# A change to a kernel

A Trainium2 kernel in raw Bass. Each change is traced through the code before it is run; then its result is given, and at the end why.

## The inputs

The reference program's inputs, by name, type and shape:

~~~text
x: float32 [16, 256, 128]
ctx_768: float32 [16, 64, 96]
mask_1x1xSxS2_bk0: bool [1, 1, 256, 64]
g_xattn: float32 [4]
g_ffn: float32 [4]
L0_xattn_Wq: float32 [128, 512]
L0_xattn_Wk: float32 [96, 512]
L0_xattn_Wv: float32 [96, 512]
L0_xattn_Wo: float32 [512, 128]
L0_xattn_bo: float32 [128]
L0_ffn_gate_w: float32 [8, 128]
L0_ffn_down_w: float32 [8, 64, 128]
L0_ffn_down_b: float32 [8, 64]
L0_ffn_up_w: float32 [8, 128, 64]
L0_ffn_up_b: float32 [8, 128]
L1_xattn_wq: float32 [128, 128]
L1_xattn_bq: float32 [128]
L1_xattn_wk: float32 [96, 128]
L1_xattn_bk: float32 [128]
L1_xattn_wv: float32 [96, 128]
L1_xattn_bv: float32 [128]
L1_xattn_wo: float32 [128, 128]
L1_xattn_bo: float32 [128]
L1_ffn_router_w: float32 [128, 8]
L1_ffn_router_b: float32 [8]
L1_ffn_we_gate: float32 [8, 128, 128]
L1_ffn_we_up: float32 [8, 128, 128]
L1_ffn_we_down: float32 [8, 128, 128]
L2_xattn_Wq: float32 [128, 1024]
L2_xattn_Wk: float32 [96, 1024]
L2_xattn_Wv: float32 [96, 1024]
L2_xattn_Wo: float32 [1024, 128]
L2_xattn_bo: float32 [128]
L2_ffn_gate_w: float32 [8, 128]
L2_ffn_gate_bias: float32 [8]
L2_ffn_w1: float32 [8, 128, 128]
L2_ffn_w3: float32 [8, 128, 128]
L2_ffn_w2: float32 [8, 128, 128]
L2_ffn_sw1: float32 [256, 128]
L2_ffn_sw3: float32 [256, 128]
L2_ffn_sw2: float32 [128, 256]
L3_xattn_ln_gamma: float32 [128]
L3_xattn_ln_beta: float32 [128]
L3_xattn_Wq: float32 [128, 1024]
L3_xattn_Wkv: float32 [96, 2048]
L3_xattn_Wo: float32 [1024, 128]
L3_xattn_bo: float32 [128]
L3_ffn_clip_x: float32 [1]
L3_ffn_clip_down: float32 [1]
L3_ffn_w_gate: float32 [352, 128]
L3_ffn_w_up: float32 [352, 128]
L3_ffn_w_down: float32 [128, 352]
~~~

## The kernel

This version passes the check below. Parts that the changes do not touch are left out, as marked.

~~~python
from contextlib import ExitStack
import concourse.bass as bass
from concourse import mybir
F32 = mybir.dt.float32
BF16 = mybir.dt.bfloat16
U8 = mybir.dt.uint8
ALU = mybir.AluOpType
ACT = mybir.ActivationFunctionType
AX = mybir.AxisListType
ds = bass.ds
P = 128
BATCHES = 16
SEQ = 256
D = 128
KEYS = 64
DC = 96
TILES = BATCHES * SEQ // P
BANK = 512
GROUPS = TILES // 4
# ... lines 20 to 25 left out
class Layer:
    def __init__(self, l, H, dh, K, before):
        self.l, self.H, self.dh, self.K, self.scale = l, H, dh, K, dh ** -0.5
        self.C = H // 2
        self.halves = H * KEYS // BANK
        self.wchunks = H * dh // P
        self.tile0 = TILES * l
        self.half0 = TILES * sum(b.halves for b in before)
        self.fill0 = BATCHES * sum(b.halves for b in before)
        self.prep0 = sum(b.wchunks for b in before)
        self.mn0 = sum(b.H // 8 for b in before)
# ... lines 37 to 43 stand in the diff
        self.small_loaded = sem("small_loaded")
        self.mask_loaded = sem("mask_loaded")
        self.ctx_loaded = sem("ctx_loaded")
# ... lines 47 to 51 left out
        self.consts_made = sem("consts_made")
# ... lines 53 to 78 left out
        self.scores_done = sem("scores_done")
# ... lines 80 to 87 left out
        self.out_done = sem("out_done")
# ... lines 89 to 98 left out
        self.g_done = sem("g_done")
        self.g_evac = sem("g_evac")
        self.v_done = sem("v_done")
        self.v_evac = sem("v_evac")
# ... lines 103 to 111 left out
        self.up0_done = sem("up0_done")
        self.act0_done = sem("act0_done")
        self.gated0_done = sem("gated0_done")
# ... lines 115 to 121 stand in the diff
        self.gates_made = sem("gates_made")
        self.w2_done = sem("w2_done")
        self.w2_evac = sem("w2_evac")
# ... lines 125 to 147 left out
        self.y_mul = sem("y_mul")
        self.y_done = sem("y_done")
        self.out_stored0 = sem("out_stored0")
# ... lines 151 to 164 stand in the diff
    if not isinstance(n, int) or n >= 0:
        eng.wait_ge(sem, n + 1)
def flamingo_program(nc, io):
    with ExitStack() as ctx:
        def sb(name, shape, dt=F32):
            return ctx.enter_context(nc.sbuf_tensor(name, shape, dt))
        def ps(name, shape, dt=F32):
            return ctx.enter_context(nc.psum_tensor(name, shape, dt))
        def sem(name):
            return ctx.enter_context(nc.semaphore(name))
        S = [ps("S0", [P, 1024]), ps("S1", [P, 1024])]
        PT = ps("PT", [P, 1024])
        GV = ps("GV", [P, BANK])
        OX = ps("OX", [P, BANK])
        x = sb("x", [P, TILES, D])
        xnT = sb("xnT", [P, TILES * P])
        ctxT = sb("ctxT", [P, BATCHES * KEYS])
# ... lines 182 to 195 stand in the diff
        ident = sb("ident", [P, P])
        ident_bf = sb("ident_bf", [P, P], BF16)
        ones = sb("ones", [P, P])
# ... lines 199 to 205 stand in the diff
        add_row = sb("add_row", [P, D])
        ln_g = sb("ln_g", [P, 1])
        ln_b = sb("ln_b", [P, 1])
        bq_in = sb("bq_in", [P, 1])
        hmask = sb("hmask", [P, 16])
# ... lines 211 to 218 stand in the diff
        mask_in = sb("mask_in", [P, 2, KEYS], U8)
        mask_f = sb("mask_f", [P, 2, KEYS])
        mask_add = sb("mask_add", [P, 2, KEYS], BF16)
# ... lines 222 to 226 left out
        xT = sb("xT", [P, 2, P])
# ... lines 228 to 238 left out
        h0 = arena[:, 0:4096].rearrange("p (a j t) -> p a j t", a=2, j=4)
# ... lines 240 to 248 left out
        pooled = sb("pooled", [P, BATCHES])
        sel_e = sb("sel_e", [8, 4, P])
        w0T = sb("w0T", [8, BATCHES])
        w0col = sb("w0col", [P, 4, BATCHES])
        w0bias = arena[0:8, 4096:6144].rearrange("p (b d) -> p b d", b=BATCHES)
        rev = sb("rev", [P, 8])
        lg = sb("lg", [P, TILES, 8])
        ra = sb("ra", [P, TILES, 8])
        rb = sb("rb", [P, TILES, 8])
        oh1 = sb("oh1", [P, TILES, 8])
        oh2 = sb("oh2", [P, TILES, 8])
        m1 = sb("m1", [P, TILES])
        m2 = sb("m2", [P, TILES])
        r1 = sb("r1", [P, TILES])
        r2 = sb("r2", [P, TILES])
        gate = sb("gate", [P, TILES, 10])
# ... lines 265 to 268 left out
        silu = arena[:, 0:1024].rearrange("p (a t) -> p a t", a=2)
        hid = arena[:, 1024:2048].rearrange("p (a t) -> p a t", a=2)
# ... lines 271 to 296 left out
        def _(sp):
            def load(dst, src, sm):
                sp.dma_start(dst, src).then_inc(sm, 16)
# ... lines 300 to 314 left out
            def attention_weights(a):
# ... lines 316 to 320 left out
                sp.dma_start(wq_in[:, 0:w], io[f"L{l}_xattn_{nm[0]}"]).then_inc(s.attn_w_loaded, 16)
                if l == 3:
                    sp.dma_start(wk_in[0:DC, 0:w], io["L3_xattn_Wkv"][:, 0:w]).then_inc(s.attn_w_loaded, 16)
                    sp.dma_start(wv_in[0:DC, 0:w], io["L3_xattn_Wkv"][:, w:2 * w]).then_inc(s.attn_w_loaded, 16)
                else:
                    sp.dma_start(wk_in[0:DC, 0:w], io[f"L{l}_xattn_{nm[1]}"]).then_inc(s.attn_w_loaded, 16)
                    sp.dma_start(wv_in[0:DC, 0:w], io[f"L{l}_xattn_{nm[2]}"]).then_inc(s.attn_w_loaded, 16)
                sp.dma_start(wo_in[:, 0:w].rearrange("p (c n) -> p c n", n=D),
                             io[f"L{l}_xattn_{nm[3]}"].rearrange("(c p) n -> p c n", p=P)).then_inc(s.attn_w_loaded, 16)
                if l == 1:
                    sp.dma_start(wk_in[DC:DC + 1, 0:P], io["L1_xattn_bk"].rearrange("(a n) -> a n", a=1)).then_inc(s.attn_w_loaded, 16)
                    sp.dma_start(wv_in[DC:DC + 1, 0:P], io["L1_xattn_bv"].rearrange("(a n) -> a n", a=1)).then_inc(s.attn_w_loaded, 16)
# ... lines 333 to 361 left out
        def _(pool):
            pool.memset(ident[:, :], 0.0).then_inc(s.consts_made, 1)
            pool.memset(ones[:, :], 1.0).then_inc(s.consts_made, 1)
# ... lines 365 to 371 stand in the diff
            pool.memset(sel_e[:, :, :], 1.0).then_inc(s.consts_made, 1)
            pool.memset(bsplit[:, :], 0.0).then_inc(s.consts_made, 1)
# ... lines 374 to 380 stand in the diff
                               pattern=[[-8, 16]], channel_multiplier=1).then_inc(s.consts2, 1)
            pool.affine_select(out=sel_e[:, :, :], in_=sel_e[:, :, :], compare_op=ALU.is_ge, fill=0.0, base=0,
                               pattern=[[P, 4], [1, P]], channel_multiplier=-64).then_inc(s.consts2, 1)
# ... lines 384 to 393 left out
            pool.wait_ge(s.consts2, 8)
            pool.affine_select(out=rowmask[:, :], in_=rowmask[:, :], compare_op=ALU.not_equal, fill=1.0, base=-64,
                               pattern=[[-1, 16]], channel_multiplier=1).then_inc(s.consts2, 1)
# ... lines 397 to 403 stand in the diff
                        j = r
                        done(pool, s.mv_done, a.tile0 + n)
                        pool.tensor_tensor(rstd[:, j, 0:1], mv[:, j, 1:2], eps[:, :], ALU.add).then_inc(s.rstd_step, 1)
                        pool.wait_ge(s.rstd_step, steps_of_layer + per * n + 1)
                        if a.l != 3:
                            pool.tensor_tensor(rstd[:, j, 1:2], rstd[:, j, 0:1], neg_half[:, :], ALU.pow).then_inc(s.rstd_done, 1)
                        else:
                            pool.tensor_tensor(rstd[:, j, 2:3], rstd[:, j, 0:1], neg_half[:, :], ALU.pow).then_inc(s.rstd_step, 1)
                            pool.wait_ge(s.rstd_step, steps_of_layer + per * n + 2)
                            pool.tensor_tensor(rstd[:, j, 3:4], mv[:, j, 1:2], rstd[:, j, 2:3], ALU.mult).then_inc(s.rstd_step, 1)
                            pool.wait_ge(s.rstd_step, steps_of_layer + per * n + 3)
                            pool.tensor_tensor(rstd[:, j, 3:4], rstd[:, j, 3:4], rstd[:, j, 2:3], ALU.mult).then_inc(s.rstd_step, 1)
                            pool.wait_ge(s.rstd_step, steps_of_layer + per * n + 4)
                            pool.tensor_tensor(rstd[:, j, 3:4], rstd[:, j, 3:4], eps[:, :], ALU.add).then_inc(s.rstd_step, 1)
                            pool.wait_ge(s.rstd_step, steps_of_layer + per * n + 5)
                            pool.tensor_tensor(rstd[:, j, 3:4], rstd[:, j, 3:4], neg_half[:, :], ALU.pow).then_inc(s.rstd_step, 1)
                            pool.wait_ge(s.rstd_step, steps_of_layer + per * n + 6)
                            pool.tensor_tensor(rstd[:, j, 1:2], rstd[:, j, 2:3], rstd[:, j, 3:4], ALU.mult).then_inc(s.rstd_done, 1)
                    n, q = t - 1, (r + 3) % 4
                    if is_tile(n):
                        done(pool, s.mv2_done, a.tile0 + n)
                        pool.tensor_tensor(rstd2[:, q, 0:1], mv2[:, q, 1:2], eps[:, :], ALU.add).then_inc(s.rstd2_step, 1)
                        pool.wait_ge(s.rstd2_step, a.tile0 + n + 1)
                        pool.tensor_tensor(rstd2[:, q, 1:2], rstd2[:, q, 0:1], neg_half[:, :], ALU.pow).then_inc(s.rstd2_done, 1)
                    n = t + 1
                    if is_tile(n):
                        done(pool, s.zinv_done, a.tile0 + n)
# ... lines 431 to 437 stand in the diff
                        pool.tensor_copy(ctx_b[0:DC + 1, par, :], ctxT[0:DC + 1, ds(b * KEYS, KEYS)]).then_inc(s.ctx_b_done, 1)
                        if a.l == 1:
                            done(pool, s.scores_done, a.tile0 + 2 * b - 3)
                            src = bsplit[0:96, ds(b * KEYS, KEYS)].unsqueeze(1).to_broadcast([96, 16, KEYS])
                            msk = rowmask[0:96, :].unsqueeze(2).to_broadcast([96, 16, KEYS])
                            pool.tensor_tensor(bdiag[0:96, par, :].rearrange("p (h k) -> p h k", h=16), src, msk,
                                               ALU.mult).then_inc(s.bdiag_done, 1)
                steps(pool, step)
            pool.wait_ge(s.consts2, 9)
            pool.wait_ge(s.ctxT_evac, 2)
# ... lines 448 to 459 stand in the diff
                pool.partition_all_reduce(gmax[:, n:n + 1], amax1[:, n:n + 1], P, bass.bass_isa.ReduceOp.max).then_inc(s.gmax_done, 1)
        @block.scalar
        def _(act):
            act.wait_ge(s.small_loaded, SMALL)
            act.activation(tg[:, :], gates_in[:, :], ACT.Tanh).then_inc(s.tg_made, 1)
            act.activation(sig[:, :], clip_in[:, :], ACT.Exp, scale=-1.0).then_inc(s.sig_exp, 1)
            for q in range(2):
                act.wait_ge(s.ctxT_done, q + 1)
                act.activation(ctxT[0:DC, BANK * q:BANK * q + BANK], S[0][0:DC, BANK * q:BANK * q + BANK], ACT.Copy).then_inc(s.ctxT_evac, 1)
            def prep(a):
                K = a.K
                for c in range(a.wchunks):
                    n = a.prep0 + c
                    act.wait_ge(s.wt_done, n + 1)
                    act.activation(wT[:, c, 0:P], S[0][:, BANK * (c % 2):BANK * (c % 2) + P], ACT.Copy)
                    act.activation(wT[:, c, P:P + 2 * K], S[0][:, BANK * (c % 2) + P:BANK * (c % 2) + P + 2 * K],
                                   ACT.Copy).then_inc(s.wt_evac, 1)
                if a.l == 1:
                    act.wait_ge(s.wb_done, 1)
                    act.activation(wb[0:K, :], GV[0:K, 0:16], ACT.Copy, scale=a.scale).then_inc(s.wb_evac, 1)
                    for q in range(2):
                        act.wait_ge(s.brow_done, q + 1)
                        act.activation(brow[0:16, BANK * q:BANK * q + BANK], S[0][0:16, BANK * q:BANK * q + BANK], ACT.Copy).then_inc(s.brow_evac, 1)
                for q in range(a.H // 8):
                    act.wait_ge(s.mn_done, a.mn0 + q + 1)
                    mv8 = M[0:K, 8 * q:8 * q + 8, :].rearrange("p (c e) d -> p e c d", e=2)
                    for e in range(2):
                        ins = act.activation(mv8[:, e, :, :], PT[0:K, BANK * e:BANK * e + BANK].rearrange("p (c d) -> p c d", d=D),
# ... lines 488 to 494 stand in the diff
                        pr = probs[:, (r + 1) % 4, 0:a.H * KEYS]
                        act.activation(pr, pr, ACT.Exp).then_inc(s.exp_done, 1)
                    n = t + 3
                    if is_tile(n):
                        done(act, s.xT_done, a.tile0 + n)
                        if is_tile(t - 3):
                            done(act, s.xT2_done, a.tile0 + t - 3)
                        done(act, s.scores_done, a.tile0 + n - 2)
                        dst = xT[:, (r + 3) % 2, :]
                        if a.l == 3:
                            act.activation(dst, OX[:, 0:P], ACT.Identity, scale=ln_g[:, :], bias=ln_b[:, :]).then_inc(s.xT_evac, 1)
                        else:
                            act.activation(dst, OX[:, 0:P], ACT.Copy).then_inc(s.xT_evac, 1)
                    n = t - 3
                    if is_tile(n):
                        done(act, s.xT2_done, a.tile0 + n)
# ... lines 511 to 527 stand in the diff
                        for k in range(a.halves):
                            done(act, s.turned, a.half0 + a.halves * n + k)
                            done(act, s.out_done, a.tile0 + n - 2)
                            act.activation(pT[:, r % 2, BANK * k:BANK * k + BANK], PT[:, BANK * k:BANK * k + BANK],
                                           ACT.Copy).then_inc(s.turned_evac, 1)
                    if a.halves == 2:
                        filled(1)
                steps(act, step)
            prep(ATTN[0])
            attention(ATTN[0])
            for q in range(2):
                act.wait_ge(s.w0_done, q + 1)
                act.activation(w0[:, 4 * q:4 * q + 4, :].rearrange("p j n -> p (j n)"), S[0][:, BANK * q:BANK * q + BANK], ACT.Copy).then_inc(s.w0_evac, 1)
            act.wait_ge(s.gwT_done, 1)
            act.activation(gw_db[:, :], GV[:, 0:20], ACT.Copy).then_inc(s.gwT_evac, 1)
            act.wait_ge(s.f0_logits, 1)
            act.activation(lg[0:16, 0, :], OX[0:16, 0:8], ACT.Copy, scale=1.0 / SEQ).then_inc(s.f0_lg, 1)
            act.wait_ge(s.route_step, ROUTE["exp0_ready"])
            act.activation(ra[0:16, 0, :], lg[0:16, 1, :], ACT.Exp).then_inc(s.f0_exp, 1)
            act.wait_ge(s.f0_router_T, 1)
            act.activation(w0T[:, :], OX[0:8, 0:BATCHES], ACT.Copy).then_inc(s.f0_T_evac, 1)
            act.wait_ge(s.f0_cols, 1)
            act.activation(w0col[:, :, :].rearrange("p j b -> p (j b)"), GV[:, 0:64], ACT.Copy).then_inc(s.f0_T_evac, 1)
# ... lines 551 to 560 left out
            with act.Fori(1, 4) as i:
                gelu(2 * i, 0)
                gelu(2 * i + 1, 1)
            def moe(l):
# ... lines 565 to 570 left out
                    one(K0 + e, e)
                with act.Fori(1, GROUPS) as g:
                    for e in range(E):
# ... lines 574 to 579 stand in the diff
            for q in range(8):
                act.wait_ge(s.w2_done, q + 1)
# ... lines 582 to 587 stand in the diff
            for q in range(3):
                act.wait_ge(s.q_done, q + 1)
                act.activation(wq3[:, q, :, :].rearrange("p c n -> p (c n)"), S[q % 2][:, 0:384], ACT.Copy).then_inc(s.q_evac, 1)
            act.wait_ge(s.q3_rs, 1)
            act.activation(row_scale[:, :], GV[:, 0:D], ACT.Copy).then_inc(s.q_evac, 1)
            act.wait_ge(s.q3_step, Q3["x_scale"])
            def gate3(g):
                act.activation(xnT[:, ds(g * BANK, BANK)], xnT[:, ds(g * BANK, BANK)], ACT.Identity,
# ... lines 596 to 605 left out
            with act.Fori(1, GROUPS - 1) as g:
# ... lines 607 to 610 left out
            with act.Fori(0, GROUPS) as g:
                hv = hid3[:, :, ds(g * BANK, BANK)]
                act.activation(hv, hv, ACT.Identity, scale=sx[:, 3:4], bias=magic[:, :]).then_inc(s.h_scaled, 1)
        @block.vector
        def _(dve):
# ... lines 616 to 621 left out
            dve.memset(ctxT[DC:P, :], 1.0).then_inc(s.ctx_ones, 1)
# ... lines 623 to 630 left out
            def prep(a):
                K = a.K
                if a.l == 1:
# ... lines 634 to 636 left out
                    for n in range(2):
                        dve.tensor_tensor(kvm[:, n, :, :], wT[:, 0, P + K * n:P + K * n + K].unsqueeze(1).to_broadcast([P, 16, K]),
                                          hmask[:, :].unsqueeze(2).to_broadcast([P, 16, K]), ALU.mult).then_inc(s.kvm_made, 1)
                    dve.tensor_scalar(bqm[:, :], hmask[:, :], bq_in[:, :], None, ALU.mult).then_inc(s.bq_made, 1)
                    dve.wait_ge(s.brow_evac, 2)
                    bstep(dve.tensor_copy(bsplit[0:16, :], brow[0:16, :]))
                    bstep(dve.tensor_tensor(bres[0:16, :], brow[0:16, :], bsplit[0:16, :], ALU.subtract))
                    bstep(dve.tensor_copy(brow[0:16, :].bitcast(BF16)[:, 0:1024], bres[0:16, :]))
                    bstep(dve.tensor_tensor(bres[0:16, :], bres[0:16, :], brow[0:16, :].bitcast(BF16)[:, 0:1024], ALU.subtract))
                    bstep(dve.tensor_copy(bsplit[32:48, :], brow[0:16, :].bitcast(BF16)[:, 0:1024]))
                    bstep(dve.tensor_copy(bsplit[64:80, :], bres[0:16, :]))
# ... lines 648 to 650 left out
                for q in range(a.H // 8):
                    dve.wait_ge(s.mn_done, a.mn0 + q + 1)
                    nv8 = N[0:K, 8 * q:8 * q + 8, :].rearrange("p (c e) d -> p e c d", e=2)
                    for e in range(2):
                        ins = dve.tensor_scalar(nv8[:, e, :, :], S[1][0:K, BANK * e:BANK * e + BANK].rearrange("p (c d) -> p c d", d=D),
                                                tg[0:K, a.l:a.l + 1], None, ALU.mult)
# ... lines 657 to 664 left out
                    dve.tensor_copy(row, bias).then_inc(s.add_row_made, 1)
            def attention(a):
                H = a.H
# ... lines 668 to 674 stand in the diff
                        if a.l == 3:
                            dve.scalar_tensor_tensor(out=xt, in0=OX[:, 2 * P:3 * P], scalar=mask_row[:, (r + 1) % 2:(r + 1) % 2 + 1], in1=xt,
                                                     op0=ALU.add, op1=ALU.add).then_inc(s.x_done, 1)
# ... lines 678 to 681 left out
                    if is_tile(t - 1):
                        dve.wait_ge(s.x_done, a.tile0 + t)
                    if is_tile(t - 2):
                        T, q = a.tile0 + t - 2, (r + 2) % 4
# ... lines 686 to 691 left out
                    if is_tile(t + 4):
                        dve.wait_ge(s.stats_done, a.tile0 + t + 5)
                    if is_tile(t - 1):
                        dve.wait_ge(s.stats2_done, a.tile0 + t)
                    n = t + 2
                    if is_tile(n):
                        T, p, j = a.tile0 + n, r % 2, (r + 2) % 4
                        sc = S[p][:, 0:W].rearrange("p (h k) -> p h k", h=H)
                        dve.wait_ge(s.scores_done, T + 1)
# ... lines 701 to 705 left out
                    if is_tile(n):
                        dve.wait_ge(s.max_done, T + 1)
                        done(dve, s.turned, a.half0 + a.halves * (n - 4) + a.halves - 1)
                        dve.tensor_tensor(probs[:, j, 0:W].rearrange("p (h k) -> p h k", h=H), sc,
                                          nmax[:, p, 0:H].unsqueeze(2).to_broadcast([P, H, KEYS]), ALU.add).then_inc(s.sub_done, 1)
                    n = t + 1
                    if is_tile(n):
                        T, p, j = a.tile0 + n, (r + 1) % 2, (r + 1) % 4
# ... lines 714 to 720 left out
                    if is_tile(n):
                        T = a.tile0 + n
# ... lines 723 to 726 left out
                steps(dve, step)
            route_count = [0]
            route = link(s.route_step, route_count)
# ... lines 730 to 743 left out
            def at(name):
                assert ROUTE[name] == route_count[0], (name, route_count[0])
# ... lines 746 to 748 left out
            dve.wait_ge(s.xT2_evac, TILES)
            route(dve.tensor_reduce(pooled[:, :], xnT[:, :].rearrange("p (b t) -> p b t", b=BATCHES), AX.X, ALU.add))
            at("pooled")
            dve.wait_ge(s.f0_lg, 1)
            L, E0, G0, Z0 = lg[0:16, 0:1, :], lg[0:16, 1:2, :], ra[0:16, 0:1, :], lg[0:16, 2:3, :]
# ... lines 754 to 759 left out
            route(dve.tensor_reduce(u(r1), G0, AX.X, ALU.add))
            route(dve.reciprocal(u(r2), u(r1)))
            route(dve.tensor_tensor(Z0, G0, bc0(r2), ALU.mult))
            top2(1, 16, Z0, rb[0:16, 0:1, :], rb[0:16, 1:2, :], oh1[0:16, 0:1, :], oh2[0:16, 0:1, :], u(m1), u(m2), u(r1))
            route(dve.tensor_tensor(u(r1), u(m1), u(m2), ALU.add))
            route(dve.tensor_scalar(u(r1), u(r1), 1e-8, None, ALU.add))
            route(dve.reciprocal(u(r2), u(r1)))
            route(dve.tensor_tensor(oh1[0:16, 0:1, :], oh1[0:16, 0:1, :], oh2[0:16, 0:1, :], ALU.add))
            route(dve.tensor_tensor(Z0, Z0, oh1[0:16, 0:1, :], ALU.mult))
            route(dve.tensor_scalar(Z0, Z0, u(r2), tg[0:16, 4:5], ALU.mult, ALU.mult))
# ... lines 770 to 772 left out
            dve.tensor_tensor(w0bias[:, :, :], upb_in[:, :].unsqueeze(1).to_broadcast([8, BATCHES, D]),
                              w0T[:, :].unsqueeze(2).to_broadcast([8, BATCHES, D]), ALU.mult).then_inc(s.gates_made, 1)
            dve.wait_ge(s.f0_T_evac, 2)
            def scale0(g, r):
                for j in range(4):
                    done(dve, s.act0_done, 4 * g + j)
                    for q in range(2):
                        hv = h0[:, r, j, 256 * q:256 * q + 256]
                        ins = dve.tensor_scalar(hv, hv, w0col[:, j, ds(2 * g + q, 1)], None, ALU.mult)
                    ins.then_inc(s.gated0_done, 1)
            def add0(g, r):
                done(dve, s.down0_done, g)
                xg = x[:, ds(4 * g, 4), :].rearrange("p t d -> p (t d)")
# ... lines 786 to 789 left out
            with dve.Fori(1, 4) as i:
# ... lines 791 to 798 left out
            def bct(v):
                return v.unsqueeze(2).to_broadcast([P, TILES, 8])
            def moe(l):
# ... lines 802 to 807 left out
                def gather(k, g, e):
                    done(dve, s.down_done, k)
                    done(dve, s.acc_done, k - 1)
                    for q in range(4):
                        xt = x[:, ds(4 * g + q, 1), :].rearrange("p a d -> p (a d)")
                        ins = dve.scalar_tensor_tensor(
                            out=xt, in0=PT[:, BANK * (e % 2) + P * q:BANK * (e % 2) + P * q + P],
                            scalar=gate[:, ds(4 * g + q, 1), e:e + 1].rearrange("p a b -> p (a b)"), in1=xt,
# ... lines 816 to 821 left out
                with dve.Fori(1, GROUPS - 1) as g:
# ... lines 823 to 831 left out
            dve.wait_ge(s.router_done, 1)
            route(dve.tensor_tensor(lg[:, :, :], GV[:, 0:256].rearrange("p (t e) -> p t e", e=8),
                                    router_b[:, :].unsqueeze(1).to_broadcast([P, TILES, 8]), ALU.add))
# ... lines 835 to 841 stand in the diff
            route(dve.tensor_tensor(ra[:, :, :], oh1[:, :, :], bct(m1[:, :]), ALU.mult))
            route(dve.tensor_tensor(rb[:, :, :], oh2[:, :, :], bct(m2[:, :]), ALU.mult))
            route(dve.tensor_tensor(ra[:, :, :], ra[:, :, :], rb[:, :, :], ALU.add))
            route(dve.tensor_scalar(gate[:, :, 0:8], ra[:, :, :], tg[:, 5:6], None, ALU.mult))
            moe(1)
            prep(ATTN[2])
            attention(ATTN[2])
            dve.wait_ge(s.router_done, 2)
            route(dve.tensor_copy(lg[:, :, :], GV[:, 0:256].rearrange("p (t e) -> p t e", e=8)))
# ... lines 851 to 857 stand in the diff
            route(dve.tensor_tensor(lg[:, :, :], gate[:, :, 0:8], gbias[:, :].unsqueeze(1).to_broadcast([P, TILES, 8]), ALU.add))
            top2(TILES, P, lg[:, :, :], ra[:, :, :], rb[:, :, :], oh1[:, :, :], oh2[:, :, :], m1[:, :], m2[:, :], r1[:, :])
            route(dve.tensor_tensor(oh1[:, :, :], oh1[:, :, :], oh2[:, :, :], ALU.add))
            route(dve.tensor_tensor(oh2[:, :, :], gate[:, :, 0:8], oh1[:, :, :], ALU.mult))
            route(dve.tensor_scalar(gate[:, :, 0:8], oh2[:, :, :], tg[:, 6:7], None, ALU.mult))
            route(dve.tensor_copy(gate[:, :, 8:10], tg[:, 6:7].unsqueeze(1).to_broadcast([P, TILES, 2])))
# ... lines 864 to 888 left out
            dve.wait_ge(s.xT2_evac, 4 * TILES)
# ... lines 890 to 895 left out
            def clamp(g):
                xg = xnT[:, ds(g * BANK, BANK)]
# ... lines 898 to 900 left out
                dve.tensor_scalar(xq[:, ds(g, 1), :].rearrange("p a t -> p (a t)"), xg, -MAGIC, None, ALU.add).then_inc(s.xq_made, 1)
            def hidden(g):
                for c in range(3):
                    done(dve, s.silu3_done, 3 * g + c)
                    src = S[1][:, BANK * c:BANK * c + BANK] if c < 2 else PT[:, BANK:2 * BANK]
                    dve.scalar_tensor_tensor(out=hid3[:, c, ds(g * BANK, BANK)], in0=src, scalar=gscale[:, 3 + c:4 + c],
                                             in1=silu3[:, c, :], op0=ALU.mult, op1=ALU.mult).then_inc(s.h3_done, 1)
                done(dve, s.h3_done, 3 * g + 2)
                dve.tensor_reduce(amax[:, ds(g, 1)], hid3[:, :, ds(g * BANK, BANK)], AX.XY, ALU.max, apply_absolute_value=True).then_inc(s.q3_step, 1)
# ... lines 910 to 912 left out
            with dve.Fori(1, GROUPS - 1) as g:
# ... lines 914 to 925 left out
            def round_h(g, r):
                hv = hid3[:, :, ds(g * BANK, BANK)]
# ... lines 928 to 932 left out
            def add3(g, r):
                done(dve, s.down3_done, g)
                if not isinstance(g, int) or g >= 2:
# ... lines 936 to 939 left out
                dve.tensor_tensor(y[:, r, :, :], y[:, r, :, :], x[:, ds(4 * g, 4), :], ALU.add).then_inc(s.y_done, 1)
# ... lines 941 to 944 left out
            with dve.Fori(1, 4) as i:
# ... lines 946 to 949 left out
        def _(pe):
            def mm(out, lhsT, rhs, start=True, stop=True):
                return pe.matmul(out, lhsT, rhs, start=start, stop=stop)
# ... lines 953 to 958 left out
            def prep(a):
                K = a.K
# ... lines 961 to 963 left out
                for c in range(a.wchunks):
# ... lines 965 to 967 left out
                    pe.transpose(S[0][:, o:o + P], wq_in[:, c * P:c * P + P], ident[:, :])
                    pe.transpose(S[0][:, o + P:o + P + K], wk_in[0:K, c * P:c * P + P], ident[0:K, 0:K])
                    pe.transpose(S[0][:, o + P + K:o + P + 2 * K], wv_in[0:K, c * P:c * P + P], ident[0:K, 0:K]).then_inc(s.wt_done, 1)
                pe.wait_ge(s.wt_evac, a.prep0 + a.wchunks)
                if a.l == 1:
                    pe.wait_ge(s.bq_made, 1)
                    mm(GV[0:K, 0:16], wT[:, 0, P:P + K], bqm[:, :]).then_inc(s.wb_done, 1)
                    pe.wait_ge(s.wb_evac, 1)
                    for q in range(2):
                        mm(S[0][0:16, BANK * q:BANK * q + BANK], wb[0:K, :], ctxT[0:K, BANK * q:BANK * q + BANK]).then_inc(s.brow_done, 1)
                    pe.wait_ge(s.kvm_made, 2)
                for q in range(a.H // 8):
# ... lines 980 to 982 left out
                    for h in range(8 * q, 8 * q + 8):
                        o = BANK * (h % 2) + P * (h // 2 % 4)
                        if a.l == 1:
                            mm(PT[0:K, o:o + P], kvm[:, 0, h, :], wT[:, 0, 0:P])
                            ins = mm(S[1][0:K, o:o + P], kvm[:, 1, h, :], wo_in[:, 0:P])
                        else:
                            c, p0 = h // 2, 64 * (h % 2)
                            rows = slice(p0, p0 + 64)
                            mm(PT[0:K, o:o + P], wT[rows, c, P:P + K], wT[rows, c, 0:P])
                            ins = mm(S[1][0:K, o:o + P], wT[rows, c, P + K:P + 2 * K], wo_in[rows, c * P:c * P + P])
# ... lines 993 to 1012 stand in the diff
                                ins = mm(o.rearrange("p (h k) -> p h k", h=8), ident_bf[:, :],
                                         mask_add[:, p, :].unsqueeze(1).to_broadcast([P, 8, KEYS]), start=False)
                        ins.then_inc(s.scores_done, 1)
                    n = t + 3
                    if is_tile(n):
                        pe.wait_ge(s.xn_done, a.tile0 + n + 1)
                        done(pe, s.x_done, a.tile0 + t - 1)
                        if isinstance(t, int) and t < 1:
                            done(pe, s.xT_evac, a.tile0 + n - 1)
                        pe.transpose(OX[:, 0:P], xn[:, (r + 3) % 2, :], ident[:, :]).then_inc(s.xT_done, 1)
                    n = t - 3
                    if is_tile(n):
                        pe.wait_ge(s.xn2_done, a.tile0 + n + 1)
                        if not is_tile(t + 3):
                            done(pe, s.x_done, a.tile0 + min(t - 1, TILES - 1))
                            done(pe, s.xT2_evac, a.tile0 + t - 4)
# ... lines 1029 to 1054 stand in the diff
                            for e in range(2):
                                ins = mm(GV[64 * e:64 * e + 64, :].rearrange("p (c d) -> p c d", d=D), ctx_b[0:DC + 1, par, :], rhs[:, e, :, :])
                            ins.then_inc(s.v_done, 1)
                    fill(0)
                    n = t
                    if is_tile(n):
                        pe.wait_ge(s.probs_done, a.tile0 + n + 1)
                        for k in range(a.halves):
                            done(pe, s.turned_evac, a.half0 + a.halves * (n - 1) + k)
                            for c in range(4):
                                o = BANK * k + P * c
                                ins = pe.transpose(PT[:, o:o + P], probs[:, r, o:o + P], ident[:, :])
                            ins.then_inc(s.turned, 1)
# ... lines 1068 to 1074 stand in the diff
                        if is_tile(t - 3):
                            pe.wait_ge(s.xT2_evac, a.tile0 + t - 2)
                        for c in range(a.C):
                            if c % 4 == 0:
                                done(pe, s.turned_evac, a.half0 + a.halves * n + c // 4)
                            ins = mm(OX[:, 2 * P:3 * P], pT[:, r % 2, P * c:P * c + P], V[:, (r // 2) % 2, P * c:P * c + P],
                                     start=(c == 0), stop=(c == a.C - 1))
                        ins.then_inc(s.out_done, 1)
                steps(pe, step)
# ... lines 1084 to 1089 left out
            pe.wait_ge(s.xT2_evac, TILES)
# ... lines 1091 to 1097 left out
            for n in range(2):
                ins = pe.transpose(GV[:, 8 * n:8 * n + 8], gw_in[:, n, :], ident[0:8, 0:8])
            pe.transpose(GV[:, 16:20], db_in[:, :], ident[0:4, 0:4]).then_inc(s.gwT_done, 1)
            pe.wait_ge(s.gwT_evac, 1)
            pe.wait_ge(s.route_step, ROUTE["pooled"])
            mm(OX[0:16, 0:8], pooled[:, :], gwT[:, 0, :]).then_inc(s.f0_logits, 1)
            pe.wait_ge(s.route_step, ROUTE["gates0"])
            pe.transpose(OX[0:8, 0:BATCHES], lg[0:16, 2, :], ident[0:16, 0:16]).then_inc(s.f0_router_T, 1)
            pe.wait_ge(s.f0_T_evac, 1)
            for j in range(4):
                ins = mm(GV[:, 16 * j:16 * j + 16], sel_e[:, j, :], w0T[:, :])
# ... lines 1109 to 1111 left out
            def up0(g):
                for j in range(4):
                    done(pe, s.act0_done, 4 * (g - 1) + j)
                    mm(S[j // 2][:, BANK * (j % 2):BANK * (j % 2) + BANK], w0[:, j, :],
                       xnT[:, ds(g * BANK, BANK)]).then_inc(s.up0_done, 1)
            def down0(g, r):
                done(pe, s.gated0_done, 4 * g + 3)
                done(pe, s.x0_done, g - 2)
                for q in range(4):
                    o = PT[:, BANK * r + P * q:BANK * r + P * q + P]
                    for j in range(4):
                        mm(o, h0[:, r, j, P * q:P * q + P], w0[:, 4 + j, :], start=(j == 0), stop=False)
                    ins = mm(o, ones[0:8, :], w0bias[:, ds(2 * g + q // 2, 1), :].rearrange("p a d -> p (a d)"), start=False)
# ... lines 1125 to 1132 left out
            with pe.Fori(2, 4) as i:
# ... lines 1134 to 1139 left out
            def moe(l, w):
                E, K0 = ffn_tiles[l], k0[l]
                def gate_up(k, g, e):
                    done(pe, s.silu_done, k - 2)
                    mm(S[0][:, BANK * (e % 2):BANK * (e % 2) + BANK], w[:, 0, e, :], xnT[:, ds(g * BANK, BANK)])
                    done(pe, s.hid_done, k - 2)
                    mm(S[1][:, BANK * (e % 2):BANK * (e % 2) + BANK], w[:, 1, e, :], xnT[:, ds(g * BANK, BANK)]).then_inc(s.gu_done, 1)
                def down(k, e):
                    done(pe, s.hid_done, k)
                    done(pe, s.acc_done, k - 2)
                    for q in range(4):
                        o = BANK * (e % 2) + P * q
                        ins = mm(PT[:, o:o + P], hid[:, e % 2, P * q:P * q + P], w[:, 2, e, :])
# ... lines 1153 to 1157 left out
                with pe.Fori(1, GROUPS - 1) as g:
# ... lines 1159 to 1166 left out
            def router(w, tiles):
                pe.wait_ge(s.xT2_evac, tiles)
                for t in range(TILES):
# ... lines 1170 to 1204 left out
            mm(GV[:, 0:D], ones[:, :], row_d[:, :]).then_inc(s.q3_rs, 1)
            pe.wait_ge(s.q_evac, 4)
            def gate_up3(g):
                done(pe, s.xq_made, g)
                rhs = xq[:, ds(g, 1), :].rearrange("p a t -> p (a t)")
                for c in range(3):
# ... lines 1211 to 1213 left out
                    mm(S[1][:, BANK * c:BANK * c + BANK] if c < 2 else PT[:, BANK:2 * BANK], wq3[:, 1, c, :], rhs).then_inc(s.gu3_done, 1)
# ... lines 1215 to 1233 left out
ROUTE = {"pooled": 1, "exp0_ready": 3, "gates0": 23, "exp1_ready": 36, "exp2_ready": 46}
# ... lines 1235 to 1260 left out
~~~

## The check

Each version is built for the chip and then run in the instruction-level simulator with its race detector on. The run must end, and the outputs must be finite and agree with the reference within bounds. A version can fail by a data race, a semaphore race, a deadlock, NaN or inf, wrong values, a read of memory that it has not written, or a refusal by the build. The simulator fills memory that was never written with NaN and refuses most reads of bytes that still belong to an earlier tile.

## Change 1, to the kernel above

~~~diff
--- before.py
+++ after.py
@@ -37,7 +37,7 @@
 ATTN = []
 for _l, (_heads, _dh, _rows) in enumerate([(8, 64, DC), (16, 8, DC + 1), (16, 64, DC), (16, 64, DC)]):
     ATTN.append(Layer(_l, _heads, _dh, _rows, ATTN[:]))
-FIRST, LAST = -4, 35
+FIRST, LAST = -5, 35
 class Signals:
     def __init__(self, sem):
         self.x_loaded = sem("x_loaded")
@@ -115,7 +115,7 @@
         self.down0_done = sem("down0_done")
         self.x0_done = sem("x0_done")
         self.router_done = sem("router_done")
-        self.pool_exp = sem("pool_exp")
+        self.route_exp = sem("route_exp")
         self.route_step = sem("route_step")
         self.gwT_done = sem("gwT_done")
         self.gwT_evac = sem("gwT_evac")
@@ -151,14 +151,16 @@
         self.out_stored1 = sem("out_stored1")
 def steps(eng, step):
     for t in range(FIRST, 4):
-        step(t, t % 4, (t - t % 4) // 2)
-    with eng.Fori(1, 7) as i:
+        step(t, t % 4, t // 4)
+    with eng.Fori(1, 6) as i:
         for r in range(4):
-            step(4 * i + r, r, 2 * i)
-    for t in range(28, LAST):
-        step(t, t % 4, (t - t % 4) // 2)
+            step(4 * i + r, r, i)
+    for t in range(24, LAST):
+        step(t, t % 4, t // 4)
 def is_tile(n):
     return not isinstance(n, int) or 0 <= n < TILES
+def is_pair(n):
+    return not isinstance(n, int) or 0 <= n < BATCHES // 2
 def is_batch(b):
     return not isinstance(b, int) or 0 <= b < BATCHES
 def done(eng, sem, n):
@@ -182,14 +184,14 @@
         ctx_in = sb("ctx_in", [P, 8, DC])
         arena = sb("arena", [P, 12288])
         probs = arena[:, 0:4096].rearrange("p (n c) -> p n c", n=4)
-        G = arena[:, 4096:6144].rearrange("p (n c) -> p n c", n=2)
-        V = arena[:, 6144:8192].rearrange("p (n c) -> p n c", n=2)
-        wq_in = arena[:, 8192:9216]
-        wk_in = arena[:, 9216:10240]
-        wv_in = arena[:, 10240:11264]
-        wo_in = arena[:, 11264:12288]
+        G = arena[:, 4096:8192].rearrange("p (n c) -> p n c", n=4)
+        V = arena[:, 8192:10240].rearrange("p (n c) -> p n c", n=2)
+        wq_in = arena[:, 10240:11264]
+        wk_in = arena[:, 11264:12288]
+        wv_in = sb("wv_in", [P, 1024])
+        wo_in = sb("wo_in", [P, 1024])
         hid3 = arena[:, :].rearrange("p (c t) -> p c t", c=3)
-        wT = sb("wT", [P, 8, 322])
+        wT = arena[:, 4096:4096 + 8 * 322].rearrange("p (c k) -> p c k", c=8)
         M = sb("M", [P, 16, D])
         N = sb("N", [P, 16, D])
         ctx_b = sb("ctx_b", [P, 2, KEYS])
@@ -199,7 +201,6 @@
         ones_bf = sb("ones_bf", [P, P], BF16)
         neg_half = sb("neg_half", [P, 1])
         eps = sb("eps", [P, 1])
-        base_e = sb("base_e", [P, 256])
         gates_in = sb("gates_in", [P, 8])
         tg = sb("tg", [P, 8])
         bo_in = sb("bo_in", [P, 4, D])
@@ -211,8 +212,8 @@
         bqm = sb("bqm", [P, 16])
         wb = sb("wb", [P, 16])
         rowmask = sb("rowmask", [P, 16], BF16)
-        brow = arena[:, 4096:5120]
-        bres = arena[:, 5120:6144]
+        brow = arena[:, 7168:8192]
+        bres = arena[:, 8192:9216]
         bsplit = sb("bsplit", [P, 1024], BF16)
         bdiag = sb("bdiag", [P, 2, 1024], BF16)
         kvm = arena[:, 0:32 * (DC + 1)].rearrange("p (a h k) -> p a h k", a=2, h=16)
@@ -365,7 +366,6 @@
             pool.memset(ones_bf[:, :], 1.0).then_inc(s.consts_made, 1)
             pool.memset(neg_half[:, :], -0.5).then_inc(s.consts_made, 1)
             pool.memset(eps[:, :], EPS).then_inc(s.consts_made, 1)
-            pool.memset(base_e[:, :], 2.718281828459045).then_inc(s.consts_made, 1)
             pool.memset(magic[:, :], MAGIC).then_inc(s.consts_made, 1)
             pool.memset(hmask[:, :], 1.0).then_inc(s.consts_made, 1)
             pool.memset(rowmask[:, :], 0.0).then_inc(s.consts_made, 1)
@@ -374,7 +374,7 @@
             pool.memset(q_in[:, :, :, :], 0.0).then_inc(s.consts_made, 1)
             pool.iota(rev[:, :], pattern=[[-1, 8]], base=8, channel_multiplier=0,
                       allow_small_or_imprecise_dtypes=True).then_inc(s.consts_made, 1)
-            pool.wait_ge(s.consts_made, 13)
+            pool.wait_ge(s.consts_made, 12)
             pool.affine_select(out=ident[:, :], in_=ident[:, :], compare_op=ALU.not_equal, fill=1.0, base=0,
                                pattern=[[-1, P]], channel_multiplier=1).then_inc(s.consts2, 1)
             pool.affine_select(out=hmask[:, :], in_=hmask[:, :], compare_op=ALU.is_ge, fill=0.0, base=0,
@@ -397,7 +397,7 @@
             def attention(a):
                 steps_of_layer = sum(TILES * (1 if b.l != 3 else 6) for b in ATTN[:a.l])
                 per = 6 if a.l == 3 else 1
-                def step(t, r, i2):
+                def step(t, r, i):
                     T = a.tile0 + t
                     n = t + 4
                     if is_tile(n):
@@ -431,7 +431,7 @@
                         pr = probs[:, (r + 1) % 4, 0:a.H * KEYS].rearrange("p (h k) -> p h k", h=a.H)
                         z = zinv[:, (r + 1) % 2, 0:a.H].unsqueeze(2).to_broadcast([P, a.H, KEYS])
                         pool.tensor_tensor(pr, pr, z, ALU.mult).then_inc(s.probs_done, 1)
-                    b = i2 + (r + 3) // 2
+                    b = 2 * i + (r + 3) // 2
                     if r % 2 == 1 and is_batch(b):
                         par = ((r + 3) // 2) % 2
                         done(pool, s.v_done, a.fill0 + a.halves * (b - 2) + a.halves - 1)
@@ -448,12 +448,7 @@
             attention(ATTN[0])
             pool.wait_ge(s.brow_step, 6)
             attention(ATTN[1])
-            pool.wait_ge(s.route_step, ROUTE["exp1_ready"])
-            pool.tensor_tensor(r2[:, :], base_e[:, 0:TILES], r1[:, :], ALU.pow).then_inc(s.pool_exp, 1)
             attention(ATTN[2])
-            pool.wait_ge(s.route_step, ROUTE["exp2_ready"])
-            pool.tensor_tensor(ra[:, :, :].rearrange("p t e -> p (t e)"), base_e[:, :],
-                               lg[:, :, :].rearrange("p t e -> p (t e)"), ALU.pow).then_inc(s.pool_exp, 1)
             attention(ATTN[3])
             for n in range(2):
                 pool.wait_ge(s.amax_done, n + 1)
@@ -488,7 +483,7 @@
                                              ACT.Copy, scale=a.scale)
                     ins.then_inc(s.m_evac, 1)
             def attention(a):
-                def step(t, r, i2):
+                def step(t, r, i):
                     n = t + 1
                     if is_tile(n):
                         done(act, s.sub_done, a.tile0 + n)
@@ -511,17 +506,22 @@
                         act.activation(xnT[:, ds(n * P, P)], OX[:, P:2 * P], ACT.Copy).then_inc(s.xT2_evac, 1)
                     def filled(k):
                         if r % 2 == 1:
-                            b, made, evac, buf = i2 + (r + 3) // 2, s.g_done, s.g_evac, G[:, ((r + 3) // 2) % 2, :]
-                            users = s.scores_done
-                        else:
-                            b, made, evac, buf = i2 + (r + 2) // 2, s.v_done, s.v_evac, V[:, ((r + 2) // 2) % 2, :]
-                            users = s.out_done
+                            pair, kk = i + (r + 5) // 4, k + (a.halves if r == 1 else 0)
+                            if not is_pair(pair):
+                                return
+                            done(act, s.g_done, a.fill0 + 2 * a.halves * pair + kk)
+                            done(act, s.scores_done, a.tile0 + 4 * pair - 5)
+                            dst = G[:, ds(2 * (pair % 2), 2), 256 * kk:256 * kk + 256]
+                            act.activation(dst.rearrange("p b (h k) -> p h b k", h=4), GV[:, :].rearrange("p (h b k) -> p h b k", h=4, b=2),
+                                           ACT.Copy).then_inc(s.g_evac, 1)
+                            return
+                        b = 2 * i + (r + 2) // 2
                         if not is_batch(b):
                             return
-                        done(act, made, a.fill0 + a.halves * b + k)
+                        done(act, s.v_done, a.fill0 + a.halves * b + k)
                         if k == 0:
-                            done(act, users, a.tile0 + 2 * b - 3)
-                        act.activation(buf[:, BANK * k:BANK * k + BANK], GV[:, :], ACT.Copy).then_inc(evac, 1)
+                            done(act, s.out_done, a.tile0 + 2 * b - 3)
+                        act.activation(V[:, ((r + 2) // 2) % 2, BANK * k:BANK * k + BANK], GV[:, :], ACT.Copy).then_inc(s.v_evac, 1)
                     filled(0)
                     n = t
                     if is_tile(n):
@@ -574,6 +574,8 @@
                         one(E * g + (K0 + e), e)
             prep(ATTN[1])
             attention(ATTN[1])
+            act.wait_ge(s.route_step, ROUTE["exp1_ready"])
+            act.activation(r2[:, :], r1[:, :], ACT.Exp).then_inc(s.route_exp, 1)
             moe(1)
             prep(ATTN[2])
             attention(ATTN[2])
@@ -582,6 +584,8 @@
                 n = min(4, 30 - 4 * q)
                 act.activation(moe2[:, :, :, :].rearrange("p a e n -> p (a e n)")[:, BANK * q:BANK * q + P * n],
                                S[0][:, BANK * (q % 2):BANK * (q % 2) + P * n], ACT.Copy).then_inc(s.w2_evac, 1)
+            act.wait_ge(s.route_step, ROUTE["exp2_ready"])
+            act.activation(ra[:, :, :], lg[:, :, :], ACT.Exp).then_inc(s.route_exp, 1)
             moe(2)
             prep(ATTN[3])
             attention(ATTN[3])
@@ -668,7 +672,7 @@
                 W = H * KEYS
                 def tokens(n):
                     return x[:, ds(n, 1), :].rearrange("p a d -> p (a d)")
-                def step(t, r, i2):
+                def step(t, r, i):
                     if is_tile(t - 1):
                         T, xt = a.tile0 + t - 1, tokens(t - 1)
                         dve.wait_ge(s.out_done, T + 1)
@@ -835,7 +839,7 @@
             top2(TILES, P, lg[:, :, :], ra[:, :, :], rb[:, :, :], oh1[:, :, :], oh2[:, :, :], m1[:, :], m2[:, :], r1[:, :])
             route(dve.tensor_tensor(r1[:, :], m2[:, :], m1[:, :], ALU.subtract))
             at("exp1_ready")
-            dve.wait_ge(s.pool_exp, 1)
+            dve.wait_ge(s.route_exp, 1)
             route(dve.tensor_scalar(r1[:, :], r2[:, :], 1.0, None, ALU.add))
             route(dve.reciprocal(m1[:, :], r1[:, :]))
             route(dve.tensor_tensor(m2[:, :], r2[:, :], m1[:, :], ALU.mult))
@@ -851,7 +855,7 @@
             route(dve.tensor_reduce(m1[:, :], lg[:, :, :], AX.X, ALU.max))
             route(dve.tensor_tensor(lg[:, :, :], lg[:, :, :], bct(m1[:, :]), ALU.subtract))
             at("exp2_ready")
-            dve.wait_ge(s.pool_exp, 2)
+            dve.wait_ge(s.route_exp, 2)
             route(dve.tensor_reduce(r1[:, :], ra[:, :, :], AX.X, ALU.add))
             route(dve.reciprocal(r2[:, :], r1[:, :]))
             route(dve.tensor_tensor(gate[:, :, 0:8], ra[:, :, :], bct(r2[:, :]), ALU.mult))
@@ -993,20 +997,22 @@
                     ins.then_inc(s.mn_done, 1)
             def attention(a):
                 H, K = a.H, a.K
-                def step(t, r, i2):
+                def step(t, r, i):
                     n = t + 2
                     if is_tile(n):
                         T, p = a.tile0 + n, r % 2
-                        gb = i2 + (r + 2) // 2
+                        gb = 2 * i + (r + 2) // 2
                         pe.wait_ge(s.xT_evac, T + 1)
                         done(pe, s.sub_done, T - 2)
-                        pe.wait_ge(s.g_evac, a.fill0 + a.halves * gb + a.halves)
+                        pair = i + (r + 2) // 4
+                        pe.wait_ge(s.g_evac, a.fill0 + 2 * a.halves * pair + 2 * a.halves)
+                        gs = ds(2 * (pair % 2) + ((r + 2) // 2) % 2, 1)
                         if a.l == 1:
                             pe.wait_ge(s.bdiag_done, gb + 1)
                         for k in range(a.halves):
                             o = S[p][:, BANK * k:BANK * k + BANK]
                             extra = a.l in (1, 3)
-                            ins = mm(o, xT[:, p, :], G[:, ((r + 2) // 2) % 2, BANK * k:BANK * k + BANK], stop=not extra)
+                            ins = mm(o, xT[:, p, :], G[:, gs, BANK * k:BANK * k + BANK].rearrange("p a c -> p (a c)"), stop=not extra)
                             if a.l == 1:
                                 ins = mm(o, ones_bf[0:96, :], bdiag[0:96, ((r + 2) // 2) % 2, BANK * k:BANK * k + BANK], start=False)
                             if a.l == 3:
@@ -1029,26 +1035,29 @@
                         pe.transpose(OX[:, P:2 * P], xn2[:, (r + 1) % 2, :], ident[:, :]).then_inc(s.xT2_done, 1)
                     def fill(k):
                         if r % 2 == 1:
-                            b = i2 + (r + 3) // 2
-                            if not is_batch(b):
+                            pair, kk = i + (r + 5) // 4, k + (a.halves if r == 1 else 0)
+                            if not is_pair(pair):
                                 return
                             if k == 0:
-                                done(pe, s.v_evac, a.fill0 + a.halves * b - 1)
+                                done(pe, s.v_evac, a.fill0 + a.halves * (2 * i + (r + 3) // 2) - 1)
+                                if isinstance(t, int) and t == FIRST + 2:
+                                    done(pe, s.g_evac, a.fill0 + kk - 1)
                                 if a.l == 0:
                                     pe.wait_ge(s.ctxT_evac, 2)
                             else:
-                                done(pe, s.g_evac, a.fill0 + a.halves * b + k - 1)
-                            for h in range(8):
-                                ins = mm(GV[:, KEYS * h:KEYS * h + KEYS], M[0:K, 8 * k + h, :], ctxT[0:K, ds(b * KEYS, KEYS)])
+                                done(pe, s.g_evac, a.fill0 + 2 * a.halves * pair + kk - 1)
+                            for h in range(4):
+                                ins = mm(GV[:, P * h:P * h + P], M[0:K, 4 * kk + h, :], ctxT[0:K, ds(pair * P, P)])
                             ins.then_inc(s.g_done, 1)
                         else:
-                            b = i2 + (r + 2) // 2
+                            b = 2 * i + (r + 2) // 2
                             if not is_batch(b):
                                 return
                             par = ((r + 2) // 2) % 2
                             if k == 0:
                                 pe.wait_ge(s.ctx_b_done, BATCHES * a.l + b + 1)
-                                done(pe, s.g_evac, a.fill0 + a.halves * b + a.halves - 1)
+                                m = b + 1 if not isinstance(b, int) else min(b + 1, BATCHES - 1)
+                                done(pe, s.g_evac, a.fill0 + a.halves * m + a.halves - 1)
                             else:
                                 done(pe, s.v_evac, a.fill0 + a.halves * b + k - 1)
                             rhs = N[0:DC + 1, 8 * k:8 * k + 8, :].rearrange("p (c e) d -> p e c d", e=2)
@@ -1068,7 +1077,7 @@
                     if a.halves == 2:
                         fill(1)
                     if is_tile(n):
-                        vb = i2 + r // 2
+                        vb = 2 * i + r // 2
                         pe.wait_ge(s.v_evac, a.fill0 + a.halves * vb + a.halves)
                         if is_tile(t + 3):
                             pe.wait_ge(s.xT_evac, a.tile0 + t + 4)
~~~

### Trace

1. Hunks in order.
- `FIRST` -4 to -5.
- Semaphore `pool_exp` renamed `route_exp`.
- `steps` passes `i = t // 4`; the dynamic loop covers t = 4..23, the static tail 24..34; `is_pair` is new.
- Arena: `G` 4096:8192 (4 slots), `V` 8192:10240, `wq_in` 10240, `wk_in` 11264; `wv_in`, `wo_in` become own tensors; `wT` becomes arena 4096:6672.
- `base_e` goes; `brow` at 7168:8192, `bres` at 8192:9216.
- Pool: one memset fewer, wait 13 to 12, two `pow` blocks and their waits gone.
- ACT: `filled` evacuates G by pairs of batches; two Exp activations added.
- DVE: waits renamed.
- PE: scores read `G[:, gs, ...]`; `fill` makes G for 128 context columns; the V fill's wait changes; `vb` is recomputed.

2. Step ranges. -5..3, then i = 1..5 with r = 0..3 gives 4..23, then 24..34. No gap. At t = -5, r = 3 and i = -2; `n = t + 4` is -1, so tile work is skipped. Pool's batch there is -4 + 3 = -1, skipped. Its batch at t = -3 is -2 + 2 = 0, as before.

3. G schedule. With r = 3, pair = i + 2 and kk = k; with r = 1, pair = i + 1 and kk = k + halves. Pair p is therefore filled at t = 4p-5 and 4p-3. Pair 0: t = -5 and -3. Pair 3: t = 7 and 9. Pair 7: t = 23 (i = 5, in the loop) and 25; t = 27 gives pair 8, skipped by both engines. Tile 4p has its scores at t = 4p-2, whose wait is `fill0 + 2*halves*pair + 2*halves`. Pair p's last evacuation reaches exactly that count. Eight pairs give 16*halves increments, which matches `fill0`.

4. Data layout. The PE writes `GV[:, P*h:P*h+P]` from `M[..., 4*kk+h, :]` and two batches' keys, so GV is (h=4, b=2, k=64) = 512 floats, one bank. ACT writes it to columns 256*kk of two slots as (h k). Head 4kk+h lands at 64*(4kk+h). With H = 16, kk = 0..3 covers 1024 columns; with H = 8, kk = 0..1 covers 512. The reader's slot is 2*(pair%2) + ((r+2)//2)%2: r = 0 gives tile 4i+2, pair i, second batch; r = 2 gives tile 4i+4, pair i+1, first batch. Both agree. Source and destination are PSUM to SBUF on ACT, fp32, with at most three free dims: legal.

5. Does a G write overtake a reader? Pair p reuses pair p-2's slots, last read by tile 4p-5. ACT waits `scores_done` for `tile0 + 4*pair - 5`. The PE issues that score at t = 4p-7, before the fill at 4p-5. This closes race and cycle together.

6. GV reuse, G after V. At odd t the wait is v_evac >= fill0 + halves*(t+3)/2; the V fill at t-1 is batch (t+1)/2, covered. At t = -3 the last user is G at t = -5, because V at t = -4 has b = -1. The special line with `t == FIRST + 2` waits g_evac >= fill0 + halves, which covers it. For k = 1 the wait on kk-1 covers it.

7. GV reuse, V after G. At t = -2, b = 0 and m = 1: g_evac >= fill0 + 2*halves, both parts of pair 0. At t = 10, b = 6 and m = 7: 8*halves, through t = 9. At t = 26, b = 14 and m = 15: 16*halves, through t = 25.

8. Tail: at t = 28, b = 15, m = min(16, 15) = 15. No G fill stands at t = 27, so is GV overwritten before V14 is evacuated? The named wait covers only G. But the same PE step first runs scores of tile 30 with `pe.wait_ge(s.xT_evac, T + 1)`. ACT makes that evacuation in step 27, after V14's `filled` in step 26, and the Trainium skill's PSUM page says ScalarE's queue is strict FIFO. The passing code also signals only the second of two ACT copies in `wt_evac`. Hence V14's reads precede the wait. For halves = 2, `filled(1)` of step 26 also precedes step 27. Closed.

9. Arena aliasing, `wT` with G. G slots 0 and 1 are 4096:6144, inside `wT`. ACT writes them after `g_done`, which follows the PE's mn matmuls; matmuls complete in program order according to the TensorE page. DVE's `wT` reads for kvm precede `kvm_made`, waited by the PE. The `wT` write itself waits `wt_done`, after PE reads of old G and `w0bias` (4096:6144). Closed.

10. `brow`/`bres` with G and V. `wT` ends at 4096 + 8*322 = 6672, below 7168. `bres` lies in V slot 0, first written at t = -2 after `v_done`, which needs `ctx_b_done`; Pool issues that after `pool.wait_ge(s.brow_step, 6)`. G slots 2 and 3 come at t = -1, later on ACT. Closed. `kvm` ends at 3104, clear of all.

11. Weights. `wq_in` and `wk_in` no longer touch G or V; `wv_in` and `wo_in` are written by the same DMAs under the same names. Space: +8192 bytes for them, -10304 for `wT`, -1024 for `base_e`: a decrease.

12. Is M ready at t = -5? The first G matmul now precedes the `xn_done` wait at t = -3. M is written by ACT with `m_evac`. No printed PE line of `attention` waits on it, in either version. `xn_done` is DVE's signal and no printed line ties it to M, so the wait that orders M sits in left-out lines (around the `prep` calls, or in DVE's prep). Only if it came through DVE would the earlier fill lose it. This remains open.

13. Pool. Removed memset: 12 increments remain and the wait is 12. Without the route waits Pool may enter layer 2 early; its `ctx_b` copy for b = 0 waits v_done >= 48 - 4 + 2 = 46, which is batch 14 of layer 1, the last user of that parity. rstd work waits `mv_done`. Closed.

14. Exps. ACT waits `exp1_ready` after attention(1); DVE emits that step before moe(1) and then waits `route_exp` 1. No cycle. For `exp2_ready`, ACT first finishes the eight w2 evacuations, which no printed line ties to DVE routing; the PE lines are left out. Each `route` increment precedes the ACT read, and `r2`, `ra` have no later unordered reader. Arguments are at most 0, so Exp is finite.

15. Symbolic `pair % 2` in `ds`: offsets 0 or 2 with width 2 stay inside four slots. Multiplication of loop values inside `ds` is already used; remainder is new, and no printed line shows a refusal.

16. Weighing. Counts, slots and aliases agree throughout. The riskiest new access is V15's write of GV at t = 28, closed by the `xT_evac` wait for tile 30. What remains is M's ordering at t = -5 and the remainder expression, neither shown faulty. The forecast is a pass.

Verdict before the run: it passes the check (chance of passing: 73 in 100).

### Result

The version passed the check.

## Why change 1 passed

A near version failed with a data race:

~~~text
PsumBankConflict: PSUM bank conflict (core 0): Activation READ(GV) and the earlier PE WRITE(GV) both use PSUM bank 6, partitions 0-31, and nothing orders them: the earlier instruction is PE instruction #45 and engine Activation is only synchronized with PE instructions through #40.
Prior Instruction I-7310 :  PE Matmult out=[dt.float32@GV_set+384:[[512, 128], [1, 128]]] in=[dt.float32@ctxT_set:[[1024, 96], [1, 128]], dt.float32@M_set+896:[[2048, 96], [1, 128]]] start_tensor_calc=True stop_tensor_calc=True tile_size=(128, 128) tile_position=(0, 0)  update:S[g_done]++1
[cut]
~~~

From that version to this one:

~~~diff
--- before.py
+++ after.py
@@ -1041,4 +1041,6 @@
                             if k == 0:
                                 done(pe, s.v_evac, a.fill0 + a.halves * (2 * i + (r + 3) // 2) - 1)
+                                if isinstance(t, int) and t == FIRST + 2:
+                                    done(pe, s.g_evac, a.fill0 + kk - 1)
                                 if a.l == 0:
                                     pe.wait_ge(s.ctxT_evac, 2)
~~~

The easiest place to break is the start of each layer. `FIRST` is now -5, so pair 0 fills `GV` at t = -5 and again at t = -3. The V fill at t = -4 has `b` = -1 and returns. At t = -3, `done(pe, s.v_evac, ...)` asks only for `fill0`, so it says nothing about the G evacuation from t = -5.

The lines that keep it right are `if isinstance(t, int) and t == FIRST + 2:` and `done(pe, s.g_evac, a.fill0 + kk - 1)`. With kk = `a.halves` they wait for `fill0 + halves`, which is 1 in layer 0.

The near version lacks exactly these lines. Its message names the PE write `GV_set+384` from `M_set+896`, that is h = 3 and head 7. In layer 0 this is kk = 1 at t = -3. The Activation read is then likely the kk = 0 evacuation, synchronized only through #40 while the write is #45.

Later G fills at different odd t have a V fill between them whose evacuation is waited for. The deciding rule is in the message and the Trainium skill's PSUM page: two engines on one bank and quadrant must be ordered. On a chip, that race could collide or evacuate overwritten data (not run).

The trace in hindsight. Step 6 decided it: it found that t = -4 has no V fill and that the special line covers t = -3, which is the very line the near run lacked. Step 16 instead ranked V15 at t = 28 as riskiest.

Step 11 is false in "`wq_in` and `wk_in` no longer touch G or V": before the change they lay at 8192:10240, beyond G and V, which ended at 8192, so they never touched them.

Step 12 (M ready at t = -5) and step 14's w2 evacuations rested on left-out lines, and step 15 on a guess about `pair % 2`. The pass settles these for build and simulator. Step 8 partly leaned on "The passing code also signals only the second".

To carry over. When one PSUM bank alternates between two kinds of fill and the start is moved earlier, list the bank's users for the first trips: where one kind is skipped, its wait orders nothing and the fill needs a wait that covers the previous actual user's evacuation.
